# A change to a kernel

A Trainium2 kernel in raw Bass. Each change is traced through the code before it is run; then its result is given, and at the end why.

## The inputs

From the reference program:

~~~python
kernel_name = 'mk_adaln_ffn_d2_seqx_r8_9e7c70'
~~~

The reference program's inputs, by name, type and shape:

~~~text
x: float32 [32, 32, 256]
itok_B_1_198: int32 [32]
itok_B_0_7: int32 [32]
L0_cond_weights: float32 [200, 32, 32]
L0_ffn_ln1_w: float32 [256]
L0_ffn_ln2_w: float32 [256]
L0_ffn_wq: float32 [256, 2048]
L0_ffn_wk: float32 [256, 512]
L0_ffn_wv: float32 [256, 512]
L0_ffn_wo: float32 [2048, 256]
L0_ffn_qnorm_w: float32 [2048]
L0_ffn_knorm_w: float32 [512]
L0_ffn_router_w: float32 [256, 8]
L0_ffn_router_bias: float32 [8]
L0_ffn_wg: float32 [8, 256, 128]
L0_ffn_wu: float32 [8, 256, 128]
L0_ffn_wd: float32 [8, 128, 256]
L1_cond_weights: float32 [8, 32, 32]
L1_ffn_gate_w: float32 [16, 256]
L1_ffn_gate_b: float32 [16]
L1_ffn_w1_shared: float32 [256, 176]
L1_ffn_w2_shared: float32 [176, 256]
L1_ffn_w3_shared: float32 [256, 176]
L1_ffn_w1_routed: float32 [16, 256, 176]
L1_ffn_w2_routed: float32 [16, 176, 256]
L1_ffn_w3_routed: float32 [16, 256, 176]
~~~

## The kernel

This version passes the check below. Parts that the changes do not touch are left out, as marked.

~~~python
import concourse.bass as bass
from concourse import mybir
from contextlib import ExitStack
F32 = mybir.dt.float32
F32R = mybir.dt.float32r
BF16 = mybir.dt.bfloat16
I32 = mybir.dt.int32
U32 = mybir.dt.uint32
ALU = mybir.AluOpType
ACT = mybir.ActivationFunctionType
AX = mybir.AxisListType
P = 128
BANK = 512
def adaln_moe_program(nc, x, idx01, cw0, lnw12, wq, wk, wv, wo, qn_w, kn_w,
# ... lines 15 to 17 left out
    B, C, D = x.shape
    BT = P // C
    T = B // BT
    NT = B * C
    KD = D // P
    DH = 128
    H = wq.shape[1] // DH
    KV = wk.shape[1] // DH
    REP = H // KV
# ... lines 27 to 35 left out
    SCALE = float(DH) ** -0.5
    QK = H + KV
    NPIECE = (H + 2 * KV) * DH // BANK
    NWO = H * D // 1024
    TOPK0, TOPK1 = 2, 4
    NONE = -3.25e38
    x_v = x.rearrange("(t a) c d -> (a c) t d", a=BT)
    out_v = out.rearrange("(t a) c d -> (a c) t d", a=BT)
    top = ExitStack()
    with top:
        def sb(name, shape, dt=F32, ctx=top):
            return ctx.enter_context(nc.sbuf_tensor(name, shape, dt))
        def sem(name):
            return top.enter_context(nc.semaphore(name))
        bank = [top.enter_context(nc.psum_tensor(f"bank{i}", [P, BANK], F32)) for i in range(4)]
        qbanks = top.enter_context(nc.psum_tensor("qbanks", [P, 4, BANK], F32))
        xin = sb("xin", [P, T, D])
        x1 = sb("x1", [P, T + 1, D])
# ... lines 54 to 67 left out
        gw_l = sb("gw_l", [P, KD, E1], F32R)
        sigT = sb("sigT", [max(E0, E1), NT])
        idx = sb("idx", [P, 2, T], I32)
        rowno = sb("rowno", [P, 1])
        cidx = sb("cidx", [P, 2, T], I32)
        crows = sb("crows", [P, 2, T, C])
        ph1 = ExitStack()
        wqkv_h = sb("wqkv_h", [P, NPIECE, KD, BANK], F32R, ph1)
        raw = ExitStack()
# ... lines 77 to 87 stand in the diff
        qk = sb("qk", [P, QK, DH], F32, ph1)
        mask = sb("mask", [P, KV * BT * C], BF16, ph1)
        cosT = sb("cosT", [P, 2 * HALF], F32, ph1)
        sinT = sb("sinT", [P, 2 * HALF], F32, ph1)
        hn = sb("hn", [P, D], F32, ph1)
        hT_h = sb("hT_h", [P, KD, P], F32R, ph1)
        hT_l = sb("hT_l", [P, KD, P], F32R, ph1)
        junk = sb("junk", [P, 5, BANK], BF16, ph1)
        junkx = sb("junkx", [P, D], BF16, ph1)
        qkss = sb("qkss", [P, 5], F32, ph1)
# ... lines 98 to 116 stand in the diff
        wu_s = sb("wu_s", [P, E0, KD, P], F32, ph2)
        wd_s = sb("wd_s", [P, E0, D], F32, ph2)
        w1_s = sb("w1_s", [P, KD, (NR + NS) * P], F32, ph2)
        w3_s = sb("w3_s", [P, KD, (NR + NS) * P], F32, ph2)
        sel0 = sb("sel0", [P, E0, P], BF16, ph2)
        sel1 = sb("sel1", [P, NR + NS, P], BF16, ph2)
        outT = sb("outT", [P, KD, NT], F32, ph2)
        hn2 = outT[:, :, :].rearrange("p k n -> p (k n)").rearrange("p (t d) -> p t d", d=D)
        featT_h = sb("featT_h", [P, KD, NT], F32R, ph2)
        featT_l = sb("featT_l", [P, KD, NT], F32R, ph2)
        w2_s = sb("w2_s", [P, NR + NS, D], F32, ph2)
# ... lines 128 to 132 left out
        wC_h = [sb(f"wC_h{i}", [P, D], F32R, ph2) for i in range(2)]
        wC_l = [sb(f"wC_l{i}", [P, D], F32R, ph2) for i in range(2)]
# ... lines 135 to 147 left out
        ph2.close()
# ... lines 149 to 155 left out
        s_wst = [sem(f"piece_loaded{i}") for i in range(NPIECE + NWO)]
# ... lines 157 to 162 left out
        s_wh = sem("piece_high")
        s_wl = sem("piece_low")
# ... lines 165 to 175 left out
        s_q = sem("q_ready")
        s_kss = sem("k_squares")
        s_qss = sem("q_squares")
        s_kms = sem("k_mean")
        s_qsum = sem("q_squares_summed")
        s_qms = sem("q_mean")
        s_kr = sem("k_rms")
        s_qr = sem("q_rms")
        s_kpost = sem("k_scaled")
# ... lines 185 to 192 stand in the diff
        s_sc = sem("scores_ready")
        s_mx = sem("scores_max")
        s_sub = sem("scores_less_max")
        s_exp = sem("exp_done")
        s_sum2 = sem("exp_sums")
# ... lines 198 to 208 stand in the diff
        s_w0 = [sem(f"moe0_w_loaded{i}") for i in range(2)]
        s_w1 = [sem("moe1_w_loaded")]
        s_pad = sem("shared_padding_zeroed")
        s_hn2 = sem("hn2_ready")
        s_x2 = sem("x2_ready")
        s_fT = [sem(f"featT_transposed{i}") for i in range(2)]
        s_fTh = [sem(f"featT_high{i}") for i in range(2)]
        s_fTl = [sem(f"featT_low{i}") for i in range(2)]
        s_rwh = sem("router_w_high")
# ... lines 218 to 248 left out
        X0, X1, X2, X3 = bank
        tr_bank = [X0, X1, X0, qbanks[:, 3, :], X0]
        o_bank = [X0, X1, X2, qbanks[:, 0, :]]
        end_bank = [X0, X1, X2, X3]
        NTR = len(tr_bank)
        FRONT = H // REP
# ... lines 255 to 258 left out
        def back_bank(t):
            return back_banks[t % 3][:, 0:D]
# ... lines 261 to 267 left out
            return (w1_s[:, :, bass.ds(c * P, P)], w3_s[:, :, bass.ds(c * P, P)],
                    w2_s[:, bass.ds(c, 1), :].rearrange("p a n -> p (a n)"))
        @block.sync
        def _(sp):
            sp.dma_start(idx[:], idx01).then_inc(s_idx, 16)
            sp.dma_start(xin[:, 0, :], x_v[:, 0, :]).then_inc(s_x[0], 16)
            def load_piece(n):
                if n < NPIECE:
                    src = [wk, wv][n] if n < 2 else wq[:, (n - 2) * BANK:(n - 1) * BANK]
# ... lines 277 to 283 stand in the diff
            load_piece(0)
            sp.dma_start(ident[:], c_ident).then_inc(s_cst, 16)
            sp.dma_start(lnw[:], lnw12).then_inc(s_cst, 16)
            load_piece(1)
            sp.wait_ge(s_crow[0], 16)
            sp.dma_start(xin[:, 1:T, :], x_v[:, 1:T, :]).then_inc(s_x[1], 16)
            sp.dma_start(cosT[:], c_cos).then_inc(s_tab[0], 16)
            sp.dma_start(sinT[:], c_sin).then_inc(s_tab[0], 16)
            sp.dma_start(wa[:, H:QK, :].rearrange("p h d -> p (h d)"), row_to_all(kn_w)).then_inc(s_tab[0], 16)
            load_piece(2)
            sp.dma_start(wa[:, 0:H, :].rearrange("p h d -> p (h d)"), row_to_all(qn_w)).then_inc(s_tab[1], 16)
            sp.dma_start(mask[:], c_mask.bitcast(BF16)).then_inc(s_msk, 16)
            sp.dma_start(identb[:], c_identb.bitcast(BF16)).then_inc(s_msk, 16)
            for n in range(3, NPIECE + NWO):
                sp.wait_ge(s_wst[n - 2], 16)
                load_piece(n)
            sp.dma_start(rw[:], router_w.rearrange("(k p) e -> p k e", p=P)).then_inc(s_cst2, 16)
            sp.dma_start(gw[:], gate_wT.rearrange("(k p) e -> p k e", p=P)).then_inc(s_cst2, 16)
            sp.dma_start(rbias[:], row_to_all(router_b)).then_inc(s_cst2, 16)
            sp.dma_start(gbias[:], row_to_all(gate_b)).then_inc(s_cst2, 16)
            sp.wait_ge(s_q, 4 * T)
            half = E0 // 2
            for lo, s in ((0, s_w0[0]), (half, s_w0[1])):
                e = slice(lo, lo + half)
                sp.dma_start(wg_s[:, e], wg[e].rearrange("e (k p) i -> p e k i", p=P)).then_inc(s, 16)
                sp.dma_start(wu_s[:, e], wu[e].rearrange("e (k p) i -> p e k i", p=P)).then_inc(s, 16)
                sp.dma_start(wd_s[:, e], wd[e].rearrange("e i d -> i e d")).then_inc(s, 16)
            def load_units(src, shr, dst):
                nr = NR * P
                for k in range(KD):
                    sp.dma_start(dst[:, k, 0:nr].rearrange("p (e c) -> p e c", e=E1),
# ... lines 315 to 321 stand in the diff
            sp.wait_ge(s_ssq, 2 * T)
            sp.dma_start(w2_s[:, 0:NR, :],
                         w2r.rearrange("e c d -> (e c) d").rearrange("(n p) d -> p n d", p=P)).then_inc(s_w1[0], 16)
            sp.dma_start(w2_s[:, NR, :], w2s[0:P, :]).then_inc(s_w1[0], 16)
            sp.wait_ge(s_pad, 3)
            sp.dma_start(w2_s[0:HREM, NR + 1, :], w2s[P:HID, :]).then_inc(s_w1[0], 16)
            for t in range(T):
                sp.wait_ge(s_fin, t + 1)
                sp.dma_start(out_v[:, t, :], xin[:, t, :]).then_inc(s_out, 16)
            sp.wait_ge(s_out, 16 * T)
        @block.tensor
        def _(pe):
            def passes(dst, lh, ll, rh, rl, start, stop):
                pe.matmul(dst, lh, rh, start=start, stop=False)
                pe.matmul(dst, lh, rl, start=False, stop=False)
                return pe.matmul(dst, ll, rh, start=False, stop=stop)
            def cond0(lo, hi):
                for t in range(lo, hi):
                    if t >= 4:
                        pe.wait_ge(s_res, t - 3)
                    pe.matmul(qbanks[:, t % 4, 0:D], wbd0[:, t, :], xin[:, t, :],
                              start=True, stop=True).then_inc(s_c0, 1)
            def columns(dst, n):
                for k in range(KD):
                    last = passes(dst, hT_h[:, k, :], hT_l[:, k, :], wqkv_h[:, n, k, :], wqkv_l[:, n, k, :],
# ... lines 347 to 353 left out
            def heads_T(n):
                for i in range(4):
                    h = H + i if n == 0 else (n - 1) * REP + i
                    last = pe.transpose(tr_bank[n][:, i * P:(i + 1) * P], qk[:, h, :], ident[:])
                last.then_inc(s_tr, 1)
            def scores(g):
                if g == 0:
                    pe.matmul(X1[:], identb[:], mask[:], start=True, stop=False)
                for a in range(BT):
                    u = (g * BT + a) * C
                    last = pe.matmul(X1[:, u:u + C], qT[:, a, g, :, :].rearrange("p r c -> p (r c)"), kT[:, g, a, :],
                                     start=False, stop=g == KV - 1 and a == BT - 1)
                if g == KV - 1:
                    last.then_inc(s_sc, 1)
            def probs_T():
                for g in range(KV):
                    last = pe.transpose(X1[:, g * P:(g + 1) * P],
                                        prob[:, g * BT:(g + 1) * BT, :].rearrange("p a c -> p (a c)"), ident[:])
                last.then_inc(s_pT, 1)
# ... lines 373 to 390 stand in the diff
                pe.wait_ge(s_hn2, t + 1)
                if t >= 4:
                    pe.wait_ge(s_fTl[0], t - 3)
                b = qbanks[:, t % 4, 0:KD * P].rearrange("p (k n) -> p k n", k=KD)
                for k in range(KD):
                    last = pe.transpose(b[:, k, :], hn2[:, t, k * P:(k + 1) * P], ident[:])
                last.then_inc(s_fT[0], 1)
            def step(t, par, q=True, mid=True, wo=True, t0=False, end=False):
                if mid and not wo:
                    pe.wait_ge(s_hTl, t + 1)
                    columns(X2[:], 0).then_inc(s_k, 1)
                    pe.wait_ge(s_vc, t)
                    columns(X3[:], 1).then_inc(s_v, 1)
# ... lines 404 to 431 stand in the diff
                def q_columns(lo, hi):
                    for n in range(lo, hi):
                        if t0:
                            pe.wait_ge(s_wl, n + 3)
                        columns(qbanks[:, n, :], n + 2).then_inc(s_q, 1)
                if t0:
                    pe.wait_ge(s_x[1], 16)
                    pe.wait_ge(s_wbd[0], 2 * BT)
                    cond0(1, T // 2)
                    pe.wait_ge(s_wbd[0], 3 * BT)
                    cond0(T // 2, T)
                    pe.wait_ge(s_res, T)
                if mid:
                    pe.wait_ge(s_trA, 3 * t - 1)
                    scores(0)
# ... lines 447 to 452 stand in the diff
                    heads_T(3)
                    pe.wait_ge(s_trD, 2 * t - 1)
                    heads_T(4)
                    scores(1)
                if q and (wo or not mid):
                    q_columns(1, 2)
                if mid:
                    pe.wait_ge(s_trA, 3 * t)
                    scores(2)
                    pe.wait_ge(s_trD, 2 * t)
                    scores(3)
                if mid and not wo:
                    q_columns(0, 3)
                    pe.wait_ge(s_p, t)
                    probs_T()
                if q:
                    q_columns(3 if mid and not wo else 2, 4)
                    pe.wait_ge(s_kpost, t + 1)
                    rows_T(t + 1)
                if wo:
# ... lines 473 to 479 stand in the diff
                        features0(i)
                    output(CUTS[1], CUTS[2], par)
                if mid and wo:
                    pe.wait_ge(s_p, t)
                    probs_T()
# ... lines 485 to 496 stand in the diff
            pe.wait_ge(s_x[0], 16)
            pe.wait_ge(s_wbd[0], BT)
            cond0(0, 1)
            pe.wait_ge(s_cst, 16 * 2)
            rows_T(0)
# ... lines 502 to 508 stand in the diff
            step(T, 0, q=False, end=True)
            def features1(t):
                pe.wait_ge(s_x2, t + 1)
                if t >= 4:
                    pe.wait_ge(s_fTl[1], t - 3)
                b = qbanks[:, t % 4, 0:KD * P].rearrange("p (k n) -> p k n", k=KD)
                for k in range(KD):
                    last = pe.matmul(b[:, k, :], x1[:, t, k * P:(k + 1) * P], wbd1[:, t, :],
                                     start=True, stop=True)
                last.then_inc(s_fT[1], 1)
            def logits(m, hf):
                E, w_h, w_l = [(E0, rw_h, rw_l), (E1, gw_h, gw_l)][m]
                pe.wait_ge(s_fTl[m], (hf + 1) * T // 2)
                r = slice(hf * BANK, (hf + 1) * BANK)
                for k in range(KD):
                    last = passes([bV, bP][hf][0:E, :], w_h[:, k, :], w_l[:, k, :],
# ... lines 525 to 541 left out
            def mixture(m):
                sel, E = moes[m]["sel"], moes[m]["E"]
                def down(q, n, start, stop):
# ... lines 545 to 548 left out
                    for d in range(KD):
                        cs = slice(d * P, (d + 1) * P)
                        last = passes(qbanks[:, d * NH + hf, :], wC_h[j][:, cs], wC_l[j][:, cs],
# ... lines 552 to 563 left out
                def half_product(b, w_h, w_l, hf):
                    r = slice(hf * BANK, (hf + 1) * BANK)
                    for k in range(KD):
                        last = passes(b[:], w_h[:, k, :], w_l[:, k, :], featT_h[:, k, r], featT_l[:, k, r],
                                      k == 0, k == KD - 1)
                    return last
                def weights(q, n, first):
                    if not (first and n < 2):
                        pe.wait_ge(s_act[m], 4 * q + n - 1)
                    r = slice(n % 2 * BANK, (n % 2 + 1) * BANK)
# ... lines 574 to 609 left out
                down(q_all - 1, 3, False, True)
            def back(m, t):
                if t % 4 == 0:
                    pe.wait_ge(s_mx0[m][t // 4], 2)
                if t >= 3:
                    pe.wait_ge(s_x2 if m == 0 else s_fin, t - 2)
                for k in range(KD):
                    last = pe.transpose(back_bank(t)[:, k * P:(k + 1) * P], outT[:, k, t * P:(t + 1) * P], ident[:])
                last.then_inc(s_bk[m], 1)
# ... lines 619 to 627 stand in the diff
            mixture(0)
            for t in range(3):
                back(0, t)
            pe.wait_ge(s_wbd[1], BT)
            pe.wait_ge(s_mx0[0][1], 2)
            for t in range(T):
                features1(t)
                if t + 3 < T:
                    back(0, t + 3)
                if t == 5:
                    logits(1, 0)
            mixture(1)
            for t in range(T):
                back(1, t)
        @block.scalar
        def _(act_e):
# ... lines 644 to 654 stand in the diff
                    if t:
                        act_e.wait_ge(s_ssq, t)
                    nc.scalar.activation(junkx[:], x1[:, t, :], ACT.Square,
                                         accum_out=ssq[:, t:t + 1]).then_inc(s_ssq, 1)
            def heads_copy(t, n):
                act_e.wait_ge(s_tr, NTR * t - 4 + n)
                if n == 0:
                    nc.scalar.activation(kT[:, :, :, :].rearrange("p g a c -> p (g a c)"), X0[:],
                                         ACT.Copy).then_inc(s_trA, 1)
                else:
                    nc.scalar.activation(qT[:, :, n - 1, :, :].rearrange("p a r c -> p r a c"),
                                         tr_bank[n][:, :].rearrange("p (r a c) -> p r a c", r=REP, a=BT),
                                         ACT.Copy).then_inc(s_trA, 1)
            def rows_high(t):
                act_e.wait_ge(s_hT, t + 1)
                for k in range(KD):
                    last = nc.scalar.activation(hT_h[:, k, :], X2[:, k * P:(k + 1) * P], ACT.Copy,
# ... lines 672 to 674 left out
                act_e.wait_ge(s_q, 4 * t + n + 1)
                if mid and n == 0:
                    act_e.wait_ge(s_qsum, t)
                nc.scalar.activation(junk[:, n, :], qbanks[:, n, :], ACT.Square,
                                     accum_out=qkss[:, n:n + 1]).then_inc(s_qss, 1)
            def kv(t, par, mid):
                act_e.wait_ge(s_k, t + 1)
                if mid:
# ... lines 683 to 689 stand in the diff
                r = slice(t * P, (t + 1) * P)
                if m == 0:
                    for k in range(KD):
                        last = nc.scalar.activation(featT_h[:, k, r], b[:, k, :], ACT.Copy,
                                                    scale=lnw[:, 1, k:k + 1])
                    last.then_inc(s_fTh[m], 1)
                else:
                    nc.scalar.activation(featT_h[:, :, r], b, ACT.Copy).then_inc(s_fTh[m], 1)
            def step(t, par, q=True, mid=True, wo=True, t0=False, end=False):
                if mid and not wo:
                    kv(t, par, mid)
# ... lines 701 to 703 left out
                if q and (wo or not mid):
                    kv(t, par, mid)
                if t0:
                    squares0(1, T // 2)
                    piece_high(3)
                    squares0(T // 2, T)
                    piece_high(4)
                    piece_high(5)
                if mid:
                    heads_copy(t, 3)
                if q and (wo or not mid):
                    for n in range(2):
                        q_squares(t, n, mid)
                if mid:
                    act_e.wait_ge(s_sub, t)
                    nc.scalar.activation(prob[:, :, :], sm[:, :, :], ACT.Exp, scale=SCALE).then_inc(s_exp, 1)
# ... lines 720 to 747 stand in the diff
                                         ACT.Square, accum_out=ssq[:, u]).then_inc(s_ssq, 1)
            piece_high(0)
            piece_high(1)
            squares0(0, 1)
            act_e.wait_ge(s_cst, 16 * 2)
# ... lines 753 to 760 stand in the diff
                step(2 * i, 0)
                step(2 * i + 1, 1)
            act_e.wait_ge(s_cst2, 16 * 4)
            nc.scalar.activation(rw_h[:], rw[:], ACT.Copy).then_inc(s_rwh, 1)
            nc.scalar.activation(gw_h[:], gw[:], ACT.Copy).then_inc(s_rwh, 1)
            step(T, 0, q=False, end=True)
            def sigmoid(m, hf):
                E = moes[m]["E"]
# ... lines 769 to 771 left out
            def comb_copy(m, E):
# ... lines 773 to 775 left out
                nc.scalar.activation(combT[0:n, 0:BANK], qbanks[0:n, 0, :].bitcast(BF16)[:, 0:BANK],
                                     ACT.Copy).then_inc(s_cbc[m], 1)
            def split_ab(m, c, j, later):
# ... lines 779 to 782 left out
                nc.scalar.activation(wA_h[j][:], wa_s, ACT.Copy)
                nc.scalar.activation(wB_h[j][:], wb_s, ACT.Copy).then_inc(s_wsh[m], 1)
            def run_mixture(m):
                q_all = sum(n for _, n, _ in moes[m]["runs"]) // 2
                def split_c(c, j, later):
# ... lines 788 to 790 left out
                    nc.scalar.activation(wC_h[j][:], chunk_weights(m, c)[2], ACT.Copy).then_inc(s_wch[m], 1)
                def high(q, n, later):
# ... lines 793 to 795 left out
                    nc.scalar.activation(act_h[:, n, :], act[:, n % 2, :], ACT.Copy).then_inc(s_ah[m], 1)
                def pair(q, first, second, gated, more):
                    for n in range(4):
# ... lines 799 to 804 left out
                        nc.scalar.activation(gate_s[:], bT[:], ACT.Silu if gated else ACT.Copy).then_inc(s_fst[m], 1)
# ... lines 806 to 833 left out
                for lo, hi, gated in runs:
# ... lines 835 to 838 left out
                    end = hi - 1 if hi == q_all else hi
                    if end > lo:
                        with act_e.Fori(lo, end) as q:
                            pair(q, False, False, gated, True)
                    if hi == q_all:
                        pair(q_all - 1, False, False, gated, False)
                high(q_all - 1, 3, True)
                for i in range(2):
                    act_e.wait_ge(s_D[m], 4 * q_all - 1 + i)
                    nc.scalar.activation(outT[:, 0, i * BANK:(i + 1) * BANK], qbanks[:, i, :],
                                         ACT.Copy).then_inc(s_mx0[m][i], 1)
            features_high(0, 4)
            features_high(0, 5)
            act_e.wait_ge(s_w0[0], 16 * 3)
# ... lines 853 to 859 stand in the diff
            features_high(0, T - 1)
            run_mixture(0)
            for t in range(T):
                features_high(1, t)
                if t == 5:
                    sigmoid(1, 0)
            run_mixture(1)
        @block.gpsimd
        def _(pool):
# ... lines 869 to 884 left out
                gather(0, t, s_crow[2])
            def split_ab(m, c, j):
                pool.wait_ge(s_wsh[m], c + 1)
                wa_s, wb_s, _ = chunk_weights(m, c)
                nc.gpsimd.tensor_tensor(wA_l[j][:], wa_s, wA_h[j][:].bitcast(F32), ALU.subtract)
                nc.gpsimd.tensor_tensor(wB_l[j][:], wb_s, wB_h[j][:].bitcast(F32),
                                        ALU.subtract).then_inc(s_wsl[m], 1)
            def root(lo, hi):
# ... lines 893 to 899 stand in the diff
                if q and k:
                    pool.wait_ge(s_kms, t + 1)
                    nc.gpsimd.tensor_tensor(qkr[:, 1:2], qkr[:, 1:2], mhalf[:, 0:1], ALU.pow).then_inc(s_kr, 1)
                    pool.wait_ge(s_kpost, t + 1)
                    nc.gpsimd.tensor_tensor(qk[:, H:QK, 0:2 * HALF], qk[:, H:QK, 0:2 * HALF], rot[:, H:QK, :],
                                            ALU.add).then_inc(s_krot, 1)
                if end:
                    root(0, T - 2)
# ... lines 908 to 910 left out
                if q:
                    for i in range(2):
                        r = slice(i * H // 2, (i + 1) * H // 2)
# ... lines 914 to 919 left out
            nc.gpsimd.tensor_tensor(qk[:, H:QK, 0:2 * HALF], qk[:, H:QK, 0:2 * HALF], rot[:, H:QK, :],
# ... lines 921 to 928 left out
            step(T, 0, q=False, end=True)
# ... lines 930 to 942 left out
            def run_mixture(m):
                q_all = sum(n for _, n, _ in moes[m]["runs"]) // 2
                def split_c(c, j):
                    pool.wait_ge(s_wch[m], c + 1)
                    nc.gpsimd.tensor_tensor(wC_l[j][:], chunk_weights(m, c)[2], wC_h[j][:].bitcast(F32),
                                            ALU.subtract).then_inc(s_wcl[m], 1)
                def low(q, n):
                    pool.wait_ge(s_ah[m], 4 * q + n + 1)
                    nc.gpsimd.tensor_tensor(act_l[:, n, :], act[:, n % 2, :], act_h[:, n, :].bitcast(F32),
                                            ALU.subtract).then_inc(s_al[m], 1)
# ... lines 953 to 983 left out
        def _(dve):
            chain = [0]
            def then(ins):
                chain[0] += 1
                ins.then_inc(s_dve, 1)
                dve.wait_ge(s_dve, chain[0])
            V = nc.vector
            dve.wait_ge(s_idx, 16 * 2)
# ... lines 992 to 1004 stand in the diff
                    V.tensor_copy(wbd[r, lo:hi, r], crows[r, m, lo:hi, :]).then_inc(s_wbd[m], 1)
            def rows0(lo, hi):
                for t in range(lo, hi):
                    dve.wait_ge(s_c0, t + 1)
                    V.tensor_copy(x1[:, t, :], qbanks[:, t % 4, 0:D]).then_inc(s_res, 1)
            dve.wait_ge(s_zero, 4)
            dve.wait_ge(s_crow[0], 16)
            place(0, wbd0, 0, 1)
            piece_low(0)
            rows0(0, 1)
            dve.wait_ge(s_ssq, 1)
            V.tensor_scalar(rms[:, 0:1], ssq[:, 0:1], 1.0 / D, EPS, ALU.mult, ALU.add).then_inc(s_ms, 1)
            dve.wait_ge(s_rms, 1)
            V.tensor_scalar(hn[:], x1[:, 0, :], rms[:, 0:1], None, ALU.mult).then_inc(s_hn, 1)
            piece_low(1)
# ... lines 1020 to 1030 left out
            def swapped(r, src, h0, h1):
                sv = src.rearrange("p (h d) -> p h d", d=DH)
                for lo, hi in ((0, HALF), (HALF, 0)):
                    last = V.scalar_tensor_tensor(rot[:, h0:h1, lo:lo + HALF], sv[:, :, hi:hi + HALF], r,
                                                  wb[:, h0:h1, lo:lo + HALF], ALU.mult, ALU.mult)
                return last
            def heads_copy(t, n):
                dve.wait_ge(s_tr, NTR * t - 4 + n)
                V.tensor_copy(qT[:, :, n - 1, :, :].rearrange("p a r c -> p r a c"),
                              tr_bank[n][:, :].rearrange("p (r a c) -> p r a c", r=REP, a=BT)).then_inc(s_trD, 1)
            def rows_low(t):
                dve.wait_ge(s_hTh, t + 1)
                for k in range(KD):
                    last = V.scalar_tensor_tensor(hT_l[:, k, :], X2[:, k * P:(k + 1) * P], lnw[:, 0, k:k + 1],
                                                  hT_h[:, k, :].bitcast(F32), ALU.mult, ALU.subtract)
                last.then_inc(s_hTl, 1)
            def mean_squares(lo, hi):
                dve.wait_ge(s_ssq, T + hi)
                V.tensor_scalar(rms[:, lo:hi], ssq[:, lo:hi], 1.0 / D, EPS, ALU.mult, ALU.add).then_inc(s_ms, 1)
            def scaled_rows(lo, hi):
                dve.wait_ge(s_rms, 3 + max(0, lo - (T - 3)))
                for t in range(lo, hi):
                    V.tensor_scalar(hn2[:, t, :], x1[:, t, :], rms[:, t:t + 1], None, ALU.mult).then_inc(s_hn2, 1)
            def features_low(m, t):
                dve.wait_ge(s_fTh[m], t + 1)
                b = qbanks[:, t % 4, 0:KD * P].rearrange("p (k n) -> p k n", k=KD)
                r = slice(t * P, (t + 1) * P)
                if m == 0:
                    for k in range(KD):
                        last = V.scalar_tensor_tensor(featT_l[:, k, r], b[:, k, :], lnw[:, 1, k:k + 1],
                                                      featT_h[:, k, r].bitcast(F32), ALU.mult, ALU.subtract)
                    last.then_inc(s_fTl[m], 1)
                else:
                    V.tensor_tensor(featT_l[:, :, r], b, featT_h[:, :, r].bitcast(F32),
                                    ALU.subtract).then_inc(s_fTl[m], 1)
            def step(t, par, q=True, mid=True, wo=True, t0=False, end=False):
                if q:
                    dve.wait_ge(s_kss, t + 1)
                    V.tensor_scalar(qkr[:, 1:2], qkss[:, 4:5], 1.0 / (KV * DH), EPS, ALU.mult, ALU.add).then_inc(s_kms, 1)
                if mid:
                    heads_copy(t, 2)
                if q:
# ... lines 1073 to 1088 stand in the diff
                    place(0, wbd0, T // 2, T)
                    piece_low(2)
                    rows0(T // 2, T)
                    piece_low(3)
                    dve.wait_ge(s_ssq, T)
                    V.tensor_scalar(rms[:, 1:T], ssq[:, 1:T], 1.0 / D, EPS, ALU.mult, ALU.add).then_inc(s_ms, 1)
                    piece_low(4)
                    dve.wait_ge(s_rms, 2)
                if q:
# ... lines 1098 to 1101 left out
                if t0:
                    piece_low(5)
                    dve.wait_ge(s_tab[1], 16)
                    tables(0, H)
                if end:
                    scaled_rows(0, T - 2)
                if mid:
                    dve.wait_ge(s_sc, t)
                    scores = X1[:, :].rearrange("p (u c) -> p u c", c=C)
                    V.tensor_reduce(smax[:], scores, AX.X, ALU.max).then_inc(s_mx, 1)
# ... lines 1112 to 1119 stand in the diff
                    V.reciprocal(psm[:], psm[:]).then_inc(s_sum, 1)
                    dve.wait_ge(s_sum, t)
                    V.tensor_tensor(prob[:], prob[:], psm[:].unsqueeze(2).broadcast_to([P, KV * BT, C]),
                                    ALU.mult).then_inc(s_p, 1)
# ... lines 1124 to 1146 stand in the diff
                    swapped(qkr[:, 0:1], qv[:, 0:2 * BANK], 0, H // 2).then_inc(s_qpost, 1)
                def second_residual():
                    dve.wait_ge(s_wo, t - 1)
                    u = x1[:, bass.ds(t - 2, 1), :].rearrange("p a d -> p (a d)")
                    V.tensor_tensor(u, u, X3[:, 0:D], ALU.add).then_inc(s_x1, 1)
                if end:
                    second_residual()
                if end:
# ... lines 1155 to 1170 stand in the diff
            dve.wait_ge(s_tab[0], 16 * 3)
            tables(H, QK)
            step(0, 0, mid=False, wo=False, t0=True)
            step(1, 1, wo=False)
            with dve.Fori(1, T // 2) as i:
                step(2 * i, 0)
                step(2 * i + 1, 1)
            dve.wait_ge(s_rwh, 2)
            V.tensor_tensor(rw_l[:], rw[:], rw_h[:].bitcast(F32), ALU.subtract).then_inc(s_rwl, 1)
            V.tensor_tensor(gw_l[:], gw[:], gw_h[:].bitcast(F32), ALU.subtract).then_inc(s_rwl, 1)
            step(T, 0, q=False, end=True)
# ... lines 1182 to 1185 left out
            def router(m, E, K, bias):
# ... lines 1187 to 1200 left out
                for t in range(T):
                    e = slice(t * E, (t + 1) * E)
# ... lines 1203 to 1212 left out
                then(V.tensor_tensor(v3(comb), v3(comb), comb3[:, :, 0:E], ALU.subtract))
                then(V.tensor_copy(comb3[:, :, E:2 * E], v3(comb)))
                V.tensor_tensor(comb3[:, :, 2 * E:3 * E], v3(comb), comb3[:, :, E:2 * E],
                                ALU.subtract).then_inc(s_cb3[m], 1)
# ... lines 1217 to 1220 left out
            def run_mixture(m):
# ... lines 1222 to 1240 left out
                for lo, n, gated in moes[m]["runs"]:
                    lo, hi = max(lo // 2, 1), (lo + n) // 2
                    if hi - lo > 1:
                        with dve.Fori(lo, hi) as q:
# ... lines 1245 to 1259 left out
            V.tensor_tensor(x1[:, T - 1, :], x1[:, T - 1, :], X3[:, 0:D], ALU.add).then_inc(s_x1, 1)
# ... lines 1261 to 1330 left out
~~~

## The check

Each version is built for the chip and then run in the instruction-level simulator with its race detector on. The run must end, and the outputs must be finite and agree with the reference within bounds. A version can fail by a data race, a semaphore race, a deadlock, NaN or inf, wrong values, a read of memory that it has not written, or a refusal by the build. The simulator fills memory that was never written with NaN and refuses most reads of bytes that still belong to an earlier tile. The race detector takes semaphore waits and drains, with what follows from them, as order. Queue order serves between TensorE's matmuls and transposes, except in the row-tile case below; on another engine it does not order a compute instruction's write after an earlier compute instruction's read, whatever the distance. It also counts as data races, when nothing orders them, two engines on one PSUM bank and 32-partition quadrant, reads included; two matmuls from different row tiles of one tiling mode into one bank and quadrant; and two Pool instructions in which different Q7 cores both read or both write the same 16 partitions, the cores being counted from each operand's start partition. A wait on an engine's compute instruction covers its earlier compute instructions. Most reads of SBUF or PSUM bytes last written under another tensor's name are refused, padding included.

## Change 1, to the kernel above

~~~diff
--- before.py
+++ after.py
@@ -77,11 +77,8 @@
         wqkv = sb("wqkv", [P, NPIECE, KD, BANK], F32, raw)
         raw.close()
         wqkv_l = sb("wqkv_l", [P, NPIECE, KD, BANK], F32R, ph1)
-        wo_h = sb("wo_h", [P, H, D], F32R, ph1)
-        raw = ExitStack()
-        wo_raw = sb("wo_raw", [P, H, D], F32, raw)
-        raw.close()
-        wo_l = sb("wo_l", [P, H, D], F32R, ph1)
+        wo_s = sb("wo_s", [P, H, D], F32, ph1)
+        spare = sb("spare", [P, H, D], F32, ph1)
         wa = sb("wa", [P, QK, DH], F32, ph1)
         wb = sb("wb", [P, QK, 2 * HALF], F32, ph1)
         rot = sb("rot", [P, QK, 2 * HALF], F32, ph1)
@@ -98,19 +95,16 @@
         qkr = sb("qkr", [P, 3], F32, ph1)
         qT = sb("qT", [P, BT, KV, REP, C], F32, ph1)
         kT = sb("kT", [P, KV, BT, C], F32, ph1)
-        v_h = [sb(f"v_h{i}", [P, KV * DH], F32R, ph1) for i in range(2)]
-        v_l = [sb(f"v_l{i}", [P, KV * DH], F32R, ph1) for i in range(2)]
+        v_s = [sb(f"v_s{i}", [P, KV * DH], F32, ph1) for i in range(2)]
         sm = sb("sm", [P, KV * BT, C], F32, ph1)
         smax = sb("smax", [P, KV * BT], F32, ph1)
         prob = sb("prob", [P, KV * BT, C], F32, ph1)
         psm = sb("psm", [P, KV * BT], F32, ph1)
-        pT_h = sb("pT_h", [P, KV, P], F32R, ph1)
-        pT_l = sb("pT_l", [P, KV, P], F32R, ph1)
-        oT_h = [sb(f"oT_h{i}", [P, H, BT, C], F32R, ph1) for i in range(2)]
+        pT = sb("pT", [P, KV, P], F32, ph1)
         ph0 = ExitStack()
         wbd0 = sb("wbd0", [P, T, P], F32, ph0)
         ph0.close()
-        oT_l = [sb(f"oT_l{i}", [P, H, BT, C], F32R, ph1) for i in range(2)]
+        oT = [sb(f"oT{i}", [P, H, BT, C], F32, ph1) for i in range(2)]
         ph1.close()
         ph2 = ExitStack()
         wg_s = sb("wg_s", [P, E0, KD, P], F32, ph2)
@@ -185,8 +179,7 @@
         s_qpost = sem("q_scaled")
         s_krot = sem("k_rotated")
         s_qrot = sem("q_rotated")
-        s_vh = sem("v_high")
-        s_vc = sem("v_split")
+        s_vc = sem("v_copied")
         s_tr = sem("qk_transposed")
         s_trA = sem("kT_q0_q2_copied")
         s_trD = sem("q1_q3_copied")
@@ -198,11 +191,10 @@
         s_sum = sem("exp_sums_inverted")
         s_p = sem("probs_ready")
         s_pT = sem("pT_transposed")
-        s_pTh = sem("pT_high")
-        s_pTl = sem("pT_low")
+        s_pTc = sem("pT_copied")
         s_o = sem("oT_ready")
-        s_oh = sem("oT_high")
-        s_ol = sem("oT_low")
+        s_oA = sem("oT_even_copied")
+        s_oD = sem("oT_odd_copied")
         s_wo = sem("wo_done")
         s_x1 = sem("x1_ready")
         s_dve = sem("dve_chain")
@@ -277,7 +269,7 @@
                     sp.dma_start(wqkv[:, n, :, :], src.rearrange("(k p) n -> p k n", p=P)).then_inc(s_wst[n], 16)
                 else:
                     h = (n - NPIECE) * 4
-                    sp.dma_start(wo_raw[:, h:h + 4, :],
+                    sp.dma_start(wo_s[:, h:h + 4, :],
                                  wo[h * DH:(h + 4) * DH, :].rearrange("(h p) n -> p h n", p=P)).then_inc(s_wst[n], 16)
             def row_to_all(v):
                 return v.rearrange("(a n) -> a n", a=1).broadcast_to([P, v.shape[0]])
@@ -315,7 +307,7 @@
                                  src[:, k * P:(k + 1) * P, :].rearrange("e p c -> p e c")).then_inc(s_w1[0], 16)
                 sp.dma_start(dst[:, :, nr:nr + HID], shr.rearrange("(k p) c -> p k c", p=P)).then_inc(s_w1[0], 16)
             load_units(w1r, w1s, w1_s)
-            sp.wait_ge(s_x1, T)
+            sp.wait_ge(s_x1, T + 1)
             sp.dma_start(sel0[:], c_sel0.bitcast(BF16)).then_inc(s_sel, 16)
             sp.dma_start(sel1[:], c_sel1.bitcast(BF16)).then_inc(s_sel, 16)
             load_units(w3r, w3s, w3_s)
@@ -373,18 +365,15 @@
             def values(par, banks):
                 for g in range(KV):
                     n = slice(g * DH, (g + 1) * DH)
-                    for v, p, start, stop in ((v_h, pT_h, True, False), (v_h, pT_l, False, False), (v_l, pT_h, False, True)):
-                        for a in range(BT):
-                            r = slice(a * C, (a + 1) * C)
-                            last = pe.matmul(banks[a][:, g * P:(g + 1) * P], v[par][r, n], p[r, g, :],
-                                             start=start, stop=stop)
-                            if stop and g == KV - 1:
-                                last.then_inc(s_o, 1)
+                    for a in range(BT):
+                        r = slice(a * C, (a + 1) * C)
+                        last = pe.matmul(banks[a][:, g * P:(g + 1) * P], v_s[par][r, n], pT[r, g, :], start=True, stop=True)
+                        if g == KV - 1:
+                            last.then_inc(s_o, 1)
             def output(lo, hi, par):
                 for h in range(lo, hi):
-                    last = passes(X3[:, 0:D], oT_h[par][:, h, :, :].rearrange("p a c -> p (a c)"),
-                                  oT_l[par][:, h, :, :].rearrange("p a c -> p (a c)"),
-                                  wo_h[:, h, :], wo_l[:, h, :], h == 0, h == H - 1)
+                    last = pe.matmul(X3[:, 0:D], oT[par][:, h, :, :].rearrange("p a c -> p (a c)"), wo_s[:, h, :],
+                                     start=h == 0, stop=h == H - 1)
                 if hi == H:
                     last.then_inc(s_wo, 1)
             def features0(t):
@@ -404,28 +393,30 @@
                 if mid:
                     pe.wait_ge(s_krot, t)
                     if wo:
-                        pe.wait_ge(s_ol, KV * t - 7)
+                        pe.wait_ge(s_oA, 2 * t - 3)
                     heads_T(0)
                     pe.wait_ge(s_qrot, 2 * t - 1)
                     if wo:
-                        pe.wait_ge(s_ol, KV * t - 6)
+                        pe.wait_ge(s_oD, 2 * t - 3)
                     heads_T(1)
                 if q and (wo or not mid):
                     pe.wait_ge(s_hTl, t + 1)
                     if wo:
-                        pe.wait_ge(s_ol, KV * t - 5)
+                        pe.wait_ge(s_oA, 2 * t - 2)
                     if t0:
                         pe.wait_ge(s_wl, 1)
                     columns(X2[:], 0).then_inc(s_k, 1)
                 if end:
-                    pe.wait_ge(s_ol, KV * t - 4)
+                    pe.wait_ge(s_oA, 2 * t - 2)
+                    pe.wait_ge(s_oD, 2 * t - 2)
+                    pe.wait_ge(s_x1, t - 1)
                     output(0, CUTS[0], par)
                 if mid:
                     pe.wait_ge(s_trA, 3 * t - 2)
                     heads_T(2)
                 if q and (wo or not mid):
                     if wo:
-                        pe.wait_ge(s_ol, KV * t - 4)
+                        pe.wait_ge(s_x1, t - 1)
                     if t0:
                         pe.wait_ge(s_wl, 2)
                     columns(X3[:], 1).then_inc(s_v, 1)
@@ -447,6 +438,8 @@
                     if end:
                         output(CUTS[0], CUTS[1], par)
                 if q and (wo or not mid):
+                    if wo:
+                        pe.wait_ge(s_oD, 2 * t - 2)
                     q_columns(0, 1)
                 if mid:
                     pe.wait_ge(s_qrot, 2 * t)
@@ -473,7 +466,6 @@
                     if q:
                         pe.wait_ge(s_vc, t + 1)
                     if not end:
-                        pe.wait_ge(s_ol, KV * t - 4)
                         output(0, FRONT, par)
                 if end:
                     for i in range(4):
@@ -485,12 +477,12 @@
                 if wo:
                     output(CUTS[2] if end else FRONT, H if end else AROUND, par)
                 if mid:
-                    pe.wait_ge(s_pTl, t)
+                    pe.wait_ge(s_pTc, t)
                     if q:
                         pe.wait_ge(s_hTl, t + 2)
                         pe.wait_ge(s_qpost, 2 * t + 1)
                     if end:
-                        pe.wait_ge(s_x1, t - 1)
+                        pe.wait_ge(s_x1, t)
                     values(1 - par, end_bank if end else o_bank)
                 if wo and not end:
                     output(AROUND, H, par)
@@ -502,7 +494,9 @@
             step(0, 0, mid=False, wo=False, t0=True)
             pe.wait_ge(s_msk, 16 * 2)
             step(1, 1, wo=False)
-            pe.wait_ge(s_wl, NPIECE + NWO)
+            pe.wait_ge(s_wl, NPIECE)
+            for n in range(NPIECE, NPIECE + NWO):
+                pe.wait_ge(s_wst[n], 16)
             with pe.Fori(1, T // 2) as i:
                 step(2 * i, 0)
                 step(2 * i + 1, 1)
@@ -619,9 +613,9 @@
             features0(4)
             features0(5)
             pe.wait_ge(s_rwl, 2)
-            pe.wait_ge(s_ol, KV * T - 1)
+            pe.wait_ge(s_oA, 2 * T)
             logits(0, 0)
-            pe.wait_ge(s_ol, KV * T)
+            pe.wait_ge(s_oD, 2 * T)
             output(0, 4, (T - 1) % 2)
             features0(T - 2)
             output(4, H, (T - 1) % 2)
@@ -644,11 +638,7 @@
             act_e.dma_start(rowno[:], c_rowno).then_inc(s_idx, 16)
             def piece_high(n):
                 act_e.wait_ge(s_wst[n], 16)
-                if n < NPIECE:
-                    nc.scalar.activation(wqkv_h[:, n, :, :], wqkv[:, n, :, :], ACT.Copy).then_inc(s_wh, 1)
-                else:
-                    r = slice(4 * (n - NPIECE), 4 * (n - NPIECE) + 4)
-                    nc.scalar.activation(wo_h[:, r, :], wo_raw[:, r, :], ACT.Copy).then_inc(s_wh, 1)
+                nc.scalar.activation(wqkv_h[:, n, :, :], wqkv[:, n, :, :], ACT.Copy).then_inc(s_wh, 1)
             def squares0(lo, hi):
                 for t in range(lo, hi):
                     act_e.wait_ge(s_res, t + 1)
@@ -683,7 +673,7 @@
                     act_e.wait_ge(s_kms, t)
                 nc.scalar.activation(junk[:, 4, :], X2[:], ACT.Square, accum_out=qkss[:, 4:5]).then_inc(s_kss, 1)
                 act_e.wait_ge(s_v, t + 1)
-                nc.scalar.activation(v_h[par][:], X3[:], ACT.Copy).then_inc(s_vh, 1)
+                nc.scalar.activation(v_s[par][:], X3[:], ACT.Copy).then_inc(s_vc, 1)
             def features_high(m, t):
                 act_e.wait_ge(s_fT[m], t + 1)
                 b = qbanks[:, t % 4, 0:KD * P].rearrange("p (k n) -> p k n", k=KD)
@@ -720,28 +710,28 @@
                 if end:
                     for i in range(4):
                         features_high(0, i)
-                def probs_high():
+                def probs_copy():
                     act_e.wait_ge(s_pT, t)
-                    nc.scalar.activation(pT_h[:, :, :].rearrange("p g n -> p (g n)"), X1[:], ACT.Copy).then_inc(s_pTh, 1)
+                    nc.scalar.activation(pT[:, :, :].rearrange("p g n -> p (g n)"), X1[:], ACT.Copy).then_inc(s_pTc, 1)
                 if mid and not wo:
                     for n in range(3):
                         q_squares(t, n, mid)
-                    probs_high()
+                    probs_copy()
                 elif q:
                     q_squares(t, 2, mid)
                 if q:
                     q_squares(t, 3, mid)
                     rows_high(t + 1)
                 if mid and wo:
-                    probs_high()
-                if mid:
-                    for a in range(BT):
+                    probs_copy()
+                if mid:
+                    for a in range(0, BT, 2):
                         act_e.wait_ge(s_o, BT * t - 3 + a)
                         b = (end_bank if end else o_bank)[a]
-                        nc.scalar.activation(oT_h[1 - par][:, :, a, :], b[:, :].rearrange("p (h c) -> p h c", c=C),
-                                             ACT.Copy).then_inc(s_oh, 1)
+                        nc.scalar.activation(oT[1 - par][:, :, a, :], b[:, :].rearrange("p (h c) -> p h c", c=C),
+                                             ACT.Copy).then_inc(s_oA, 1)
                 if wo:
-                    act_e.wait_ge(s_x1, t - 1)
+                    act_e.wait_ge(s_x1, t)
                     act_e.wait_ge(s_ssq, t + T - 2)
                     u = bass.ds(t - 2, 1)
                     nc.scalar.activation(junkx[:], x1[:, u, :].rearrange("p a d -> p (a d)"),
@@ -753,8 +743,6 @@
             rows_high(0)
             piece_high(2)
             step(0, 0, mid=False, wo=False, t0=True)
-            for n in range(NPIECE, NPIECE + NWO):
-                piece_high(n)
             step(1, 1, wo=False)
             act_e.wait_ge(s_ms, 2)
             with act_e.Fori(1, T // 2) as i:
@@ -853,7 +841,7 @@
             split_ab(0, 0, 0, False)
             features_high(0, T - 2)
             sigmoid(0, 0)
-            act_e.wait_ge(s_x1, T)
+            act_e.wait_ge(s_x1, T + 1)
             act_e.wait_ge(s_ssq, 2 * T - 1)
             nc.scalar.activation(junkx[:], x1[:, T - 1, :], ACT.Square,
                                  accum_out=ssq[:, T - 1:T]).then_inc(s_ssq, 1)
@@ -893,7 +881,7 @@
                 pool.wait_ge(s_ms, 3 + max(0, lo - (T - 3)))
                 nc.gpsimd.tensor_tensor(rms[:, lo:hi], rms[:, lo:hi], mhalf[:, lo:hi], ALU.pow).then_inc(s_rms, 1)
             def sum_rows(lo, hi):
-                pool.wait_ge(s_x1, hi)
+                pool.wait_ge(s_x1, hi + 1)
                 for t in range(lo, hi):
                     nc.gpsimd.tensor_tensor(xin[:, t, :], xin[:, t, :], x1[:, t, :], ALU.add).then_inc(s_xs, 1)
             def step(t, par, q=True, mid=True, k=True, end=False):
@@ -992,13 +980,8 @@
             V.tensor_scalar(cidx[:], idx[:], float(C), rowno[:, 0:1], ALU.mult, ALU.add).then_inc(s_cidx, 1)
             def piece_low(n):
                 dve.wait_ge(s_wh, n + 1)
-                if n < NPIECE:
-                    V.tensor_tensor(wqkv_l[:, n, :, :], wqkv[:, n, :, :], wqkv_h[:, n, :, :].bitcast(F32),
-                                    ALU.subtract).then_inc(s_wl, 1)
-                else:
-                    r = slice(4 * (n - NPIECE), 4 * (n - NPIECE) + 4)
-                    V.tensor_tensor(wo_l[:, r, :], wo_raw[:, r, :], wo_h[:, r, :].bitcast(F32),
-                                    ALU.subtract).then_inc(s_wl, 1)
+                V.tensor_tensor(wqkv_l[:, n, :, :], wqkv[:, n, :, :], wqkv_h[:, n, :, :].bitcast(F32),
+                                ALU.subtract).then_inc(s_wl, 1)
             def place(m, wbd, lo, hi):
                 for a in range(BT):
                     r = slice(a * C, (a + 1) * C)
@@ -1073,16 +1056,10 @@
                     dve.wait_ge(s_kr, t + 1)
                     straight(qkr[:, 1:2], X2[:], H, QK)
                     swapped(qkr[:, 1:2], X2[:], H, QK).then_inc(s_kpost, 1)
-                    dve.wait_ge(s_vh, t + 1)
-                    V.tensor_tensor(v_l[par][:], X3[:], v_h[par][:].bitcast(F32), ALU.subtract).then_inc(s_vc, 1)
-                if mid and not wo:
-                    piece_low(NPIECE)
                 if end:
                     mean_squares(0, T - 2)
                 if mid:
                     heads_copy(t, 4)
-                if mid and not wo:
-                    piece_low(NPIECE + 1)
                 if t0:
                     rows0(1, T // 2)
                     dve.wait_ge(s_crow[2], 16 * (T - T // 2))
@@ -1112,8 +1089,6 @@
                     dve.wait_ge(s_mx, t)
                     V.tensor_tensor(sm[:], scores, smax[:].unsqueeze(2).broadcast_to([P, KV * BT, C]),
                                     ALU.subtract).then_inc(s_sub, 1)
-                    if not wo:
-                        piece_low(NPIECE + 2)
                     dve.wait_ge(s_exp, t)
                     V.tensor_reduce(psm[:], prob[:], AX.X, ALU.add).then_inc(s_sum2, 1)
                     dve.wait_ge(s_sum2, t)
@@ -1124,23 +1099,12 @@
                     if end:
                         for i in range(LOWS):
                             features_low(0, i)
-                    if not wo:
-                        piece_low(NPIECE + 3)
-                def probs_low():
-                    dve.wait_ge(s_pTh, t)
-                    V.tensor_tensor(pT_l[:, :, :].rearrange("p g n -> p (g n)"), X1[:],
-                                    pT_h[:, :, :].rearrange("p g n -> p (g n)").bitcast(F32),
-                                    ALU.subtract).then_inc(s_pTl, 1)
-                if mid and not wo:
-                    probs_low()
                 if q:
                     dve.wait_ge(s_qss, 4 * t + 4)
                     V.tensor_reduce(qkr[:, 2:3], qkss[:, 0:4], AX.X, ALU.add).then_inc(s_qsum, 1)
                     dve.wait_ge(s_qsum, t + 1)
                     V.tensor_scalar(qkr[:, 0:1], qkr[:, 2:3], 1.0 / (H * DH), EPS, ALU.mult, ALU.add).then_inc(s_qms, 1)
                     rows_low(t + 1)
-                if mid and wo:
-                    probs_low()
                 if q:
                     dve.wait_ge(s_qr, t + 1)
                     straight(qkr[:, 0:1], qv[:, 0:2 * BANK], 0, H // 2)
@@ -1155,16 +1119,16 @@
                     for i in range(LOWS, 4):
                         features_low(0, i)
                 if mid:
-                    for a in range(BT):
-                        if a == BT - 1 and wo and not end:
-                            second_residual()
-                        dve.wait_ge(s_oh, BT * t - 3 + a)
+                    for a in range(1, BT, 2):
+                        dve.wait_ge(s_o, BT * t - 3 + a)
                         b = (end_bank if end else o_bank)[a]
-                        V.tensor_tensor(oT_l[1 - par][:, :, a, :], b[:, :].rearrange("p (h c) -> p h c", c=C),
-                                        oT_h[1 - par][:, :, a, :].bitcast(F32), ALU.subtract).then_inc(s_ol, 1)
+                        V.tensor_copy(oT[1 - par][:, :, a, :], b[:, :].rearrange("p (h c) -> p h c", c=C)).then_inc(s_oD, 1)
+                if wo and not end:
+                    second_residual()
                 if q:
                     straight(qkr[:, 0:1], qv[:, 2 * BANK:], H // 2, H)
                     swapped(qkr[:, 0:1], qv[:, 2 * BANK:], H // 2, H).then_inc(s_qpost, 1)
+            V.memset(psm[:], 0.0).then_inc(s_x1, 1)
             rows_low(0)
             dve.wait_ge(s_crow[1], 16 * 3)
             place(0, wbd0, 1, T // 2)
~~~

### Trace

**Step 1. Hunks in order.**
- Memory: `wo_h`, `wo_raw`/`wo_l` become `wo_s` and `spare`. `v_h/v_l`, `pT_h/pT_l` and `oT_h/oT_l` become `v_s`, `pT` and `oT`, all F32. `oT` now starts where `wbd0` lies.
- Semaphores: `s_vh`, `s_pTh/s_pTl`, `s_oh/s_ol` go; `s_pTc`, `s_oA`, `s_oD` come.
- SP: `wo` lands in `wo_s`; the late load waits for `s_x1` at T + 1.
- PE: `values` and `output` become single fp32 matmuls; waits on X0, X1, X2, X3, qbanks 0 are renamed and recounted.
- ACT: copies v, pT and oT for even a; wo splitting leaves.
- Pool: `sum_rows` waits hi + 1.
- DVE: low parts leave; it copies odd a; `second_residual` moves after the copies; `V.memset(psm[:], 0.0).then_inc(s_x1, 1)` is added.

**Step 2. Sizes.** Visible uses imply KV = 4, BT = 4, C = 32, H = 16. `piece_low(NPIECE + 3)` was the last piece, so NWO = 4 and D = 256; NPIECE = 6. `wo_s` and `spare` take 16384 bytes each, as `wo_h` and `wo_l` did, so everything up to `qT`/`kT` keeps its address. Later tensors move down: v by 4096 bytes saved, pT by 2048, oT by 16384. Phase one shrinks, so space is no issue.

**Step 3. Does the s_x1 offset hold everywhere printed?** The memset gives 1. Row t−2 is added in step t, so after step t the count is t: step 2 gives 2, step T gives T, and the final addition of row T−1 gives T + 1.
- ACT in step t reads row t−2 after `act_e.wait_ge(s_x1, t)`: exact.
- `sum_rows` needs row hi−1, count hi + 1: exact.
- SP and the last Square wait T + 1: exact.
- PE before `columns(X3[:], 1)` waits t−1, the count after step t−1: the previous residual has read X3. At t = 2 that is 1, met by the memset.
All increments come from DVE in order, so no wait has two possible sources. The memset writes `psm`, which is next written in step 1, after DVE has gone round through Pool's `s_rms`; that wait covers it.

**Step 4. X3 at step 2.** The count 1 says nothing about ACT's copy of v(1). Can PE overwrite X3 too early? PE passed `pe.wait_ge(s_oA, 2 * t - 3)` = 1 earlier in step 2. That increment comes from ACT at the end of step 1, on a compute instruction after its `v_s` copy, and a wait on it covers ACT's earlier compute instructions. Ordered.

**Step 5. The other banks.** Step t's copies bring `s_oA` and `s_oD` to 2t each: a = 0 (X0) and a = 2 (X2) on ACT, a = 1 (X1) and a = 3 (qbanks 0) on DVE.
- `heads_T(0)` into X0 needs the first ACT copy of step t−1: 2(t−1)−1 = 2t−3. Matches.
- `heads_T(1)` into X1 needs the first DVE copy: 2t−3 on `s_oD`. Matches.
- `columns(X2[:], 0)` needs 2t−2 on `s_oA`; `q_columns(0, 1)` needs 2t−2 on `s_oD`. Both stand.
- `values` into X1 follows `s_pTc`; into X0 follows `s_trD` at 2t; into X2 follows `s_hTl` at t + 2; into qbanks 0 follows `s_qpost` at 2t + 1.
Within `values`, each a has its own bank, so the 32-row tiles never share one, and ACT or DVE starts a bank only after its `s_o` count 4t−3+a. The Trainium skill's PSUM page says a second `first_mm` clears bits in the bank but not data; each group here is a single matmul, so nothing is lost.

**Step 6. End step.** `end_bank` puts a = 3 in X3. PE waits `s_x1` at T, which DVE reaches by the early `second_residual()` under `if end`, after `s_wo` T−1 from `output(CUTS[2], H)`, issued before. No cycle. `features0` into qbanks 0 follows the `s_oD` wait placed before `output(0, CUTS[0], par)`.

After the step, `pe.wait_ge(s_oA, 2 * T)` precedes `logits(0, 0)`. It covers X0 and X2, not DVE's X1. The bank named `bV` is in left-out lines. The old wait `KV * T - 1` is the third copy, a = 2, which is the wait X2 calls for; X1 would have needed one less. Printed lines show no conflict. `output(0, 4, ...)` into X3 follows `s_oD` at 2T.

**Step 7. Does output see a complete oT?** Step t reads `oT[par]`, written in step t−1 as `oT[1 - par]`. Both counts at 2t−2 are waited before `output(0, FRONT, par)`. All four a are written, so no byte is left under the name `wbd0`. For the overwrite of `wbd0`: its reader is `cond0` on PE, and the first `oT[0]` writes follow `s_o` in step 1. Reuse of `oT[1 - par]` after step t−1's output follows `s_o` of step t, later on PE. ACT and DVE write disjoint a slices of one tensor, as they already do disjoint n slices in `qT`.

**Step 8. pT, v and wo.** `pT` is rewritten after `s_pT` t, which PE issues after the previous `values`. `v_s[par]` is rewritten after `s_v` t + 1, also later on PE. Step 2's `values` reads v(1); PE passed `s_vc` at 3 before. `wo_s` is DMA-written on its own bytes and PE waits 16 on each of its four semaphores before the loop; the first output is step 2. `s_wl` reaches 6 = NPIECE from pieces 0 to 5. Operands are F32 against F32 in SBUF with row starts 0, 32, 64, 96: legal.

**Step 9. Moved DVE residual: any loop?** DVE in step t copies a = 1 and 3, then waits `s_wo` t−1. PE issues `values`, then `output(AROUND, H, par)`, without waiting on DVE between. ACT's wait `s_x1` t comes after its own copies. On PE the second `s_qpost` is awaited only in the next step. In step 1, PE's `probs_T` comes before the fourth q column, and ACT's `probs_copy` before `q_squares(t, 3, mid)`: consistent.

**Step 10. Phase-two overlays.** With E0 = 8 and NR + NS = 24, `w1_s` would end at 49152, where `wo_s` begins, and `outT` would start at 81920, where `spare` ends; that agrees with `w3_s`, `sel0` and `sel1` being loaded only after the last residual. The moved `oT[1]` is live until `output(4, H, ...)`, and what lies over its new address is declared in left-out lines; whether anything is written there early cannot be seen. ACT's early `split_ab(0, 0, 0, False)` is the nearest printed candidate.

**Step 11. Weighing.** Plain fp32 products lose no accuracy against the split. Counts, banks and lifetimes close on printed lines. The riskiest new access is the X3 overwrite by the v columns, closed by `pe.wait_ge(s_x1, t - 1)` with the earlier `s_oA` wait. The residue is a possible race by phase-two aliasing of `oT[1]`. The forecast is a pass.

Verdict before the run: it passes the check (chance of passing: 80 in 100).

### Result

The version passed the check. It also gave the right result on a Trainium2 chip.

## Why change 1 passed

A near version failed with a data race:

~~~text
PsumBankConflict: PSUM bank conflict (core 0): DVE READ(bank3) and the earlier PE WRITE(bank3) both use PSUM bank 3, partitions 0-31, and nothing orders them: the earlier instruction is PE instruction #821 and engine DVE is only synchronized with PE instructions through #809.
Prior Instruction I-641 :  PE Matmult out=[dt.float32@bank3_set:[[512, 128], [1, 256]]] in=[dt.float32@wo_s_set+768:[[4096, 128], [1, 256]], dt.float32@oT0_set+384:[[2048, 128], [1, 128]]] start_tensor_calc=False stop_tensor_calc=False tile_size=(128, 128) tile_position=(0, 0) 
[cut]
~~~

From that version to this one:

~~~diff
--- before.py
+++ after.py
@@ -410,4 +410,5 @@
                     pe.wait_ge(s_oA, 2 * t - 2)
                     pe.wait_ge(s_oD, 2 * t - 2)
+                    pe.wait_ge(s_x1, t - 1)
                     output(0, CUTS[0], par)
                 if mid:
~~~

The likeliest place to break is X3 at the start of the end step. In step T−1, DVE now copies both odd slices before `second_residual`. `pe.wait_ge(s_oD, 2 * t - 2)` therefore no longer covers the residual's read of X3. In the kernel before the change the residual stood before the fourth `s_ol` increment, so `pe.wait_ge(s_ol, KV * t - 4)` protected it. In ordinary steps `pe.wait_ge(s_x1, t - 1)` before `columns(X3[:], 1)` replaces that protection. The end step skips that block, so it needs its own copy before `output(0, CUTS[0], par)`. At t = T it waits for T − 1: the memset's 1 plus T − 2 residuals from steps 2 to T − 1.

The near version lacks exactly that line. Its message has DVE reading bank3 against PE matmul #821, with offsets `wo_s_set+768` and `oT0_set+384`, which is head 3 of `oT0`. DVE knew PE only through #809. The twelve PE instructions #810 to #821 fit four transposes each for `heads_T(0)` and `heads_T(1)`, then heads 0 to 3, if `CUTS[0]`, which is not printed, is at least 4. So the pair is likely step T−1's residual, released by `s_wo`, and step T's first outputs. The rule, two engines on one bank and quadrant without order, comes from the message and the PSUM skill page.

The trace in hindsight. The forecast was right. Step 3 came nearest: it recounted `s_x1`, but applied t−1 only to `columns(X3[:], 1)`. Step 6 treated the end step without testing `output(0, CUTS[0], par)` against step T−1's residual, so the place the near run exposes was not closed. Step 11 is false in "Counts, banks and lifetimes close on printed lines": `bV` and what overlays `oT[1]` lie in left-out lines, as steps 6 and 10 themselves say. Step 11 also names the v columns as the riskiest overwrite of X3, while the near run failed at the end step's output. Step 10 guessed E0 = 8 and NR + NS = 24. Step 9's "awaited only in the next step" rests on Pool lines left out. The pass settles, for the simulator, the doubts about `bV` and the `oT[1]` overlay; the chip run separately gave the right result.

To carry over. When a bank's reader moves behind the increment that used to cover it, check every later writer of that bank, including a peeled last step that skips the block holding the replacement wait.
